# A change to a kernel

A Trainium2 kernel in raw Bass for eight cores. Each change is traced through the code before it is run; then its result is given, and at the end why.

## The inputs

From the reference program:

~~~python
kernel_name = 'mk_seq_preln_d2_jaxref_1024_0c33b2'
~~~

The reference program's inputs, by name, type and shape, before any split over the cores:

~~~text
L0_attn_x: float32 [8, 2048, 1024]
L0_attn_Wqkv: float32 [3072, 1024]
L0_attn_bqkv: float32 [3072]
L0_attn_Wo: float32 [1024, 1024]
L0_attn_bo: float32 [1024]
L0_ffn_W1: float32 [4096, 1024]
L0_ffn_b1: float32 [4096]
L0_ffn_W2: float32 [1024, 4096]
L0_ffn_b2: float32 [1024]
L1_attn_Wq: float32 [1024, 256]
L1_attn_Wk: float32 [1024, 256]
L1_attn_Wv: float32 [1024, 1024]
L1_attn_Wo: float32 [1024, 1024]
L1_ffn_w_gate: int32 [3072, 1024]
L1_ffn_w_up: int32 [3072, 1024]
L1_ffn_w_down: int32 [1024, 3072]
~~~

## The kernel

This version passes the check below. Parts that the changes do not touch are left out, as marked.

~~~python
import itertools
import math
from contextlib import ExitStack
import numpy as np
import concourse.bass as bass
import concourse.mybir as mybir
from concourse.bass_utils import run_bass_kernel_spmd
F32 = mybir.dt.float32
BF16 = mybir.dt.bfloat16
I32 = mybir.dt.int32
AF = mybir.ActivationFunctionType
AL = mybir.AluOpType
AX = mybir.AxisListType
D = 1024
NFC = 8
# ... lines 16 to 30 left out
def host_prepare(inputs):
# ... lines 32 to 43 left out
    H["wo0"] = _tile_km(np.asarray(inputs["L0_attn_Wo"], f32).T)
# ... lines 45 to 50 left out
    for p in range(8):
        for aa in range(2):
            at = (p // 4) * 128 + 32 * ((p % 4) // 2 + 2 * aa) + 16 * (p % 2)
            cols[at:at + 16] = (2 * p + aa) * 16 + np.arange(16)
# ... lines 55 to 67 left out
def build_program(T=2048):
    NT = T // 512
    NTT = T // 128
# ... lines 71 to 74 left out
    NKT = T // 128
# ... lines 76 to 79 left out
    NB = 8 * NT
    nc = bass.Bass("TRN2", target_bir_lowering=False)
    st = ExitStack()
    dram = {"x": nc.dram_tensor("x", [128, NFC * T], F32, kind="ExternalInput").ap()}
    for nm, shp, dt in [
        ("wq0", [8, 128, 1024], F32), ("wk0", [8, 128, 1024], F32), ("wv0", [128, 8 * 1024], F32),
        ("bq0", [128, 8], F32), ("bk0", [128, 8], F32), ("bv0", [128, 8], F32),
        ("wo0", [128, 8 * 1024], F32), ("bo0", [128, 8], F32),
# ... lines 88 to 93 left out
    ]:
        dram[nm] = nc.dram_tensor(nm, shp, dt, kind="ExternalInput").ap()
    dram["out"] = nc.dram_tensor("out", [128, NFC * T], F32, kind="ExternalOutput").ap()
    dram["w1b"] = nc.dram_tensor("w1b", [NFC, 128, FF], BF16, kind="Internal").ap()
    dram["w2b"] = nc.dram_tensor("w2b", [NK0, 128, D], BF16, kind="Internal").ap()
    dram["den"] = nc.dram_tensor("den", [NB, 1024], F32, kind="Internal").ap()
    dram["rden"] = nc.dram_tensor("rden", [NB, 1024], F32, kind="Internal").ap()
    def sem(name):
        return st.enter_context(nc.semaphore(name))
# ... lines 103 to 130 left out
    X = sbuf("X", [128, NFC * T], F32)
    xo = nc.sbuf_base - 4 * NFC * T
    def at(name, cols, dt, off):
        return nc.alloc_sbuf_tensor_at(name, [128, cols], dt, offset=xo + off)
# ... lines 135 to 142 stand in the diff
    TU = [at(f"TU{i}", 1024, F32, R_TU + 4096 * i) for i in range(3)]
    RB = [at(f"RB{i}", 512, F32, R_RB + 2048 * i) for i in range(2)]
    WSL = [at(f"WSL{i}", 1024, F32, R_WSL + 4096 * i) for i in range(3)]
# ... lines 146 to 149 left out
    WQP = [at(f"WQP{i}", 1024, BF16, R_WP + 2048 * i) for i in range(2)]
    WKP = [at(f"WKP{i}", 1024, BF16, R_WP + 4096 + 2048 * i) for i in range(2)]
    WV = [at(f"WV{i}", 8 * 512, BF16, R_WV + 8192 * i) for i in range(2)]
    WO0 = at("WO0", 8 * 1024, BF16, R_WV)
    XB = [at(f"XB{i}", NFC * 512, BF16, R_Y + i * 8192) for i in range(NT)]
# ... lines 155 to 160 left out
    XL = [at(f"XL{i}", NFC * 512, BF16, R_XL + 8192 * i) for i in range(NT)]
# ... lines 162 to 172 left out
    VW = NTT * 1040
    V1 = at("V1", VW, BF16, R_Y)
    K1 = at("K1", 2 * T, BF16, R_TU)
    Q1 = [at(f"Q1{i}", 4 * 512, BF16, R_TU + 8192 + 4096 * i) for i in range(NT)]
    Y1 = [at(f"Y1{i}", 8 * 512, BF16, (R_XL, R_XL + 8192, R_WP, R_WP + 8192)[i]) for i in range(NT)]
# ... lines 178 to 187 left out
    HH = [at(f"HH{i}", 1024, BF16, 2048 * i + (R_Y if i < 16 else R_TU - 32768 if i < 20
                                              else R_WV + 8192 - 40960)) for i in range(NK1)]
    WGS = [at(f"WGS{i}", NFC * 512, BF16, (R_TU + 12288, R_TU + 20480)[i]) for i in range(2)]
# ... lines 191 to 197 stand in the diff
        return XLN0[:, c * T + t0: c * T + t0 + n]
    d_b = sem("d_b")
    d_bv = sem("d_bv")
    d_x = [sem(f"d_x{i}") for i in range(NT)]
    d_wqk = [sem("d_wqk0"), sem("d_wqk1")]
    d_wv = [sem("d_wv0"), sem("d_wv1")]
# ... lines 204 to 221 left out
    def ev_q(e, dst, px, pr):
        return e.tensor_scalar(dst, px, 0.125, BQ8[:, pr:pr + 1], AL.mult, AL.add)
    def ev_k(e, dst, px, pr):
        return e.tensor_scalar_add(dst, px, BK[:, pr:pr + 1])
    def ev_v(tt, hf):
        return v5[:, tt, 4 * hf:4 * hf + 4, 0:3:2, :]
    def bound(e):
        e.drain()
        e.reduce_max(NRED[:, 8:9], NRED[:, 0:4], axis=AX.X)
        e.reduce_max(NRED[:, 9:10], NRED[:, 4:8], axis=AX.X)
# ... lines 232 to 235 left out
    def load_pair(e, pr):
        e.dma_start(WKP[pr % 2][:, :], dram["wk0"][pr]).then_inc(d_wqk[pr % 2], 16)
        e.dma_start(WQP[pr % 2][:, :], dram["wq0"][pr]).then_inc(d_wqk[pr % 2], 16)
    def load_v(e, hf):
        e.dma_start(WV[hf].rearrange("p (c f) -> p c f", f=512),
                    dram["wv0"].rearrange("p (c f) -> p c f", f=1024)[:, :, hf * 512:(hf + 1) * 512]
                    ).then_inc(d_wv[hf], 16)
    with ExitStack() as ps:
# ... lines 244 to 247 left out
        def start_pool(e):
            xv = dram["x"].rearrange("p (c t) -> p c t", c=NFC)
            def load_x(tc):
                e.dma_start(XB[tc].rearrange("p (c t) -> p c t", c=NFC),
# ... lines 252 to 259 stand in the diff
            load_x(3)
            e.wait_ge(d_x[2], 16)
            load_pair(e, 1)
            e.wait_ge(d_x[3], 16)
# ... lines 264 to 278 left out
        def start_pe(e):
            def stats(tc):
                e.wait_ge(d_x[tc], 16)
# ... lines 282 to 292 left out
            def keys(tc):
                e.wait_ge(l_app, tc + 1)
                if tc == 0:
                    e.wait_ge(d_wqk[0], 32)
                for w, WB in enumerate((WKP[0], WQP[0])):
                    if tc > 0:
                        e.wait_ge(ak_ev, 2 * tc - 1 + w)
                    for c in range(NFC):
                        i = e.matmul(PKQ[:, w * 512:(w + 1) * 512], WB[:, c * 128:(c + 1) * 128],
                                     x0s(c, tc * 512, 512), start=(c == 0), stop=(c == NFC - 1))
                    i.then_inc(ak_mm, 1)
            def values(t0, t1):
                for tt in range(t0, t1):
                    if tt == 0:
                        e.wait_ge(d_wv[0], 16)
                    if tt >= 2:
                        e.wait_ge(av_ev, tt - 1)
                    for c in range(NFC):
                        i = e.matmul(PV0[:, (tt % 2) * 512:(tt % 2) * 512 + 512],
                                     x0s(c, tt * 128, 128), WV[0][:, c * 512:(c + 1) * 512],
                                     start=(c == 0), stop=(c == NFC - 1))
                    i.then_inc(av_mm, 1)
            def squares(tc):
# ... lines 316 to 319 left out
                for w, (SRC, PN) in enumerate(((KS, PM), (QS, PE2))):
# ... lines 321 to 327 left out
            values(0, 4)
# ... lines 329 to 331 left out
            values(4, 6)
            keys(2)
            squares(0)
            values(6, 7)
            keys(3)
            squares(1)
            values(7, 8)
            squares(2)
            values(8, 9)
            squares(3)
            values(9, 13)
            e.wait_ge(g_mx, 1)
            e.matmul(PKQ[:, 0:2], ONES_F[:, :], MX2[:, :], start=True, stop=True).then_inc(ag_mm, 1)
            values(13, 16)
        def start_act(e):
            def values(t0, t1):
                for tt in range(t0, t1):
                    e.wait_ge(av_mm, tt + 1)
                    e.activation(ev_v(tt, 0),
                                 PV0[:, (tt % 2) * 512:(tt % 2) * 512 + 512].rearrange(
                                     "p (r g d) -> p r g d", r=4, g=2),
                                 AF.Copy).then_inc(av_ev, 1)
# ... lines 354 to 370 left out
            values(0, 4)
# ... lines 372 to 374 left out
            values(4, 5)
            factors(3)
            values(5, 13)
            e.wait_ge(g_mx, 2)
            e.activation(NRED[:, 10:11], NRED[:, 10:11], AF.Ln)
            values(13, 16)
            e.drain()
        def start_dve(e):
# ... lines 383 to 392 left out
            e.memset(v5[:, :, :, 1, :], 1.0)
            def square(tc):
                e.wait_ge(d_x[tc], 16)
# ... lines 396 to 398 left out
            def evict(tc, w):
                c0 = tc * 512
                e.wait_ge(ak_mm, 2 * tc + 1 + w)
                if w == 0:
                    ev_k(e, KP[0][:, c0:c0 + 512], PKQ[:, 0:512], 0).then_inc(ak_ev, 1)
                else:
                    ev_q(e, QP[0][:, c0:c0 + 512], PKQ[:, 512:1024], 0).then_inc(ak_ev, 1)
            def squares(tc):
                e.drain()
                for dst, src in ((KS, KP[0]), (QS, QP[0])):
                    e.tensor_mul(dst[:, tc * 512:(tc + 1) * 512], src[:, tc * 512:(tc + 1) * 512],
                                 src[:, tc * 512:(tc + 1) * 512]).then_inc(n_sq0, 1)
            def maxima(tc):
                for w, PN in enumerate((PM, PE2)):
                    e.wait_ge(an_mm, 2 * tc + 1 + w)
                    e.reduce_max(NRED[:, 4 * w + tc:4 * w + tc + 1], PN[tc % 2][:, :],
                                 axis=AX.X).then_inc(an_ev, 1)
# ... lines 416 to 462 left out
            e.reduce_max(NRED[:, 10:11], PKQ[:, 0:2], axis=AX.X)
# ... lines 464 to 471 left out
    d_st = [sem(f"d_st{i}") for i in range(3)]
    d_dn = sem("d_dn")
    d_dt = [sem("d_dt0"), sem("d_dt1")]
# ... lines 475 to 481 stand in the diff
    af_mm = sem("af_mm")
    f_ev = sem("f_ev")
    po_ev = sem("po_ev")
    s_rc = sem("s_rc")
    s_nrm = sem("s_nrm")
    t_sum = sem("t_sum")
# ... lines 488 to 534 left out
    up_mm = sem("up_mm")
    g_sil = sem("g_sil")
    g_h = sem("g_h")
# ... lines 538 to 585 stand in the diff
        w1q = dram["w1"].rearrange("c p (q f) -> c q p f", f=1024)
        w1bq = dram["w1b"].rearrange("c p (q f) -> c q p f", f=1024)
        def slab(w, s):
# ... lines 589 to 591 left out
        def norm_bufs(k):
            late = 1 if k in (8, 9) else 0
            own = 1 if k >= 8 else 0
            pool = G[late]
# ... lines 596 to 598 left out
        def cast(e, k, h):
            xv = X.rearrange("p (c t) -> p c t", c=NFC)[:, 4 * h:4 * h + 4, (k % 4) * 512:(k % 4) * 512 + 512]
# ... lines 601 to 605 left out
        def norm_pe(e, k):
            xl, sq, u, m, r, pm, pe2 = norm_bufs(k)
            e.wait_ge(y_cast, 2 * (k + 1))
            if k == 0:
                e.wait_ge(po_ev, NB)
            else:
                e.wait_ge(y_w, k)
            for c in range(NFC):
                e.matmul(pm, ONES_M[:, :], xl[:, c * 512:(c + 1) * 512],
                         start=(c == 0), stop=(c == NFC - 1))
                yield
            e.wait_ge(y_sq, 2 * (k + 1))
            for c in range(NFC):
                i = e.matmul(pe2, ONES_M[:, :], sq[:, c * 512:(c + 1) * 512],
                             start=(c == 0), stop=(c == NFC - 1))
                if c < NFC - 1:
                    yield
            i.then_inc(y_st, 1)
            yield
        def norm_act(e, k):
            xl, sq, u, m, r, pm, pe2 = norm_bufs(k)
            if k not in (8, 9):
                x_done(e, k)
                cast(e, k, 0)
                yield
                cast(e, k, 1)
                yield
# ... lines 633 to 637 left out
            yield
# ... lines 639 to 642 left out
            yield
        def norm_dve(e, k):
            xl, sq, u, m, r, pm, pe2 = norm_bufs(k)
            x3 = xl.rearrange("p (c t) -> p c t", c=NFC)
            if k in (8, 9):
                x_done(e, k)
                cast(e, k, 0)
                yield
                cast(e, k, 1)
                yield
            for h in range(2):
# ... lines 654 to 658 left out
                yield
            e.wait_ge(y_u, k + 1)
            e.tensor_sub(u[:, :], pe2, u[:, :]).then_inc(y_w, 1)
            yield
            for h in range(2):
                e.tensor_sub(x3[:, 4 * h:4 * h + 4, :], x3[:, 4 * h:4 * h + 4, :],
                             m[:, :].unsqueeze(1).broadcast_to([128, 4, 512]))
                yield
            e.drain()
            e.wait_ge(y_r, k + 1)
            for h in range(2):
                e.tensor_mul(x3[:, 4 * h:4 * h + 4, :], x3[:, 4 * h:4 * h + 4, :],
                             r[:, :].unsqueeze(1).broadcast_to([128, 4, 512])).then_inc(y_app, 1)
                yield
        def attn_pe(e):
            def scores(i):
                b, kt = divmod(i, NKT)
                pr, qc = divmod(b, NT)
# ... lines 677 to 741 stand in the diff
                    elif kind == "T":
                        e.wait_ge(t_tot, a + 1)
# ... lines 744 to 750 stand in the diff
                                m = e.matmul(px[:, fc:fc + 1],
# ... lines 752 to 775 stand in the diff
            e.activation(NRED[:, 11:12], NRED[:, 10:11], AF.Exp, scale=0.5)
            e.drain()
            e.activation(NEGC[0][:, :], NRED[:, 11:12], AF.Copy, scale=-1.0)
            e.drain()
            for i in range(NSTEP):
                b, kt = divmod(i, NKT)
                pr, qc = divmod(b, NT)
                e.wait_ge(s_s, i + 1)
                if i >= 4:
# ... lines 785 to 791 stand in the diff
                    e.activation(NRED[:, 11:12], NRED[:, 10:11], AF.Exp, scale=0.5)
                    e.drain()
                    e.activation(NEGC[(pr + 1) % 2][:, :], NRED[:, 11:12], AF.Copy, scale=-1.0)
                    e.drain()
        def attn_dve(e):
            def ternary():
                for w in range(2):
                    for s in range(32):
                        n = w * 64 + s
                        e.wait_ge(d_sl[n % 3], 16 * (n // 3 + 1))
                        e.reduce_sum(RACC[:, s:s + 1], WSL[n % 3][:, :], axis=AX.X,
                                     apply_absolute_value=True).then_inc(t_sum, 1)
                        if s == 31:
                            e.drain()
                            e.reduce_sum(RS1[:, 0:1], RACC[:, 0:32], axis=AX.X)
                            e.drain().then_inc(t_tot, 1)
                        yield
                    for s in range(32):
# ... lines 810 to 815 left out
                        yield
# ... lines 817 to 820 left out
                        yield
            tern = ternary()
            def take_out(b):
                e.wait_ge(s_pv, (b + 1) * NKT)
                e.tensor_copy(TU[b % 3][:, :], G[b % 2][:, :]).then_inc(po_ev, 1)
# ... lines 826 to 828 left out
            def normalize(b):
                pr, qc = divmod(b, NT)
                y0 = pr * T + qc * 512
                e.wait_ge(d_rb[b % 2], 32 * (b // 2 + 1))
                e.tensor_mul(Y[0:64, y0:y0 + 512], TU[b % 3][0:64, 0:512], RB[b % 2][0:64, :])
                e.tensor_mul(Y[64:128, y0:y0 + 512], TU[b % 3][64:128, 512:1024],
                             RB[b % 2][64:128, :]).then_inc(s_nrm, 1)
                e.drain()
            def take_fill(b, j):
                kind, a = FILL[b][j]
                nx = b // NT + 1
                pool = G[(b + 1) % 2]
                px = pool[:, (j % 2) * 512:(j % 2) * 512 + 512]
                e.wait_ge(af_mm, FBASE[b] + j + 1)
                if kind == "K":
                    ev_k(e, KP[nx % 2][:, a * 512:(a + 1) * 512], px, nx).then_inc(f_ev, 1)
                    if a == NT - 1:
                        e.drain()
                        e.tensor_mul(KS[:, :], KP[nx % 2][:, :], KP[nx % 2][:, :]).then_inc(n_sq, 1)
                elif kind == "Q":
                    ev_q(e, QP[nx % 2][:, a * 512:(a + 1) * 512], px, nx).then_inc(f_ev, 1)
                    if a == NT - 1:
                        e.drain()
                        e.tensor_mul(QS[:, :], QP[nx % 2][:, :], QP[nx % 2][:, :]).then_inc(n_sq, 1)
                elif kind == "V":
                    e.tensor_copy(ev_v(a, 1), px.rearrange("p (r g d) -> p r g d", r=4, g=2)
                                  ).then_inc(f_ev, 1)
                elif kind == "NK":
                    e.reduce_max(NRED[:, a:a + 1], px, axis=AX.X).then_inc(f_ev, 1)
                elif kind == "NQ":
                    e.reduce_max(NRED[:, 4 + a:5 + a], px, axis=AX.X).then_inc(f_ev, 1)
                    if a == 3:
                        bound(e)
                elif kind == "GB":
                    e.reduce_max(NRED[:, 10:11], px[:, 0:2], axis=AX.X).then_inc(f_ev, 1)
                    e.drain().then_inc(g_mx, 1)
                elif kind == "T":
                    e.tensor_scalar(THRV[:, 0:1], px[:, 0:1], 1.0 / (32 * 128.0 * 1024.0), 1e-8,
                                    AL.mult, AL.max).then_inc(f_ev, 1)
# ... lines 868 to 872 left out
                else:
                    e.tensor_add(BO2[:, :], px[:, 0:8], BO[:, :]).then_inc(f_ev, 1)
                    e.drain()
            for b in range(NB):
# ... lines 877 to 882 left out
                for j, count in enumerate(pieces_before(b)):
                    for _ in range(count):
                        next(tern, None)
                    if j < len(FILL[b]):
                        take_fill(b, j)
            for _ in tern:
                pass
# ... lines 890 to 897 stand in the diff
            take_out(NB - 1)
            normalize(NB - 3)
            reciprocals(NB - 2)
            for tc in range(NT):
                norm = norm_dve(e, tc - 1) if tc > 0 else iter(())
                for fc in range(NFC):
# ... lines 904 to 912 stand in the diff
                for _ in norm:
                    pass
        def attn_pool(e):
            e.tensor_single_scalar(HMASK[:, :], IOTA16[:, :], 0.0, AL.is_le)
            e.tensor_single_scalar(IOTA16[:, :], IOTA16[:, :], -16.0, AL.is_gt)
            e.drain()
            e.tensor_mul(HMASK[:, :], HMASK[:, :], IOTA16[:, :]).then_inc(c_msk, 1)
# ... lines 920 to 935 stand in the diff
                else:
                    m = w * 32 + r - 32
                    e.wait_ge(t_cmp, m + 1)
# ... lines 939 to 952 stand in the diff
                e.dma_start(dram["rden"][b].rearrange("(p f) -> p f", f=8), DT[b % 2][:, :]
                            ).then_inc(d_rs, 16)
                e.wait_ge(d_rs, 16 * (b + 1))
                if b >= 2:
                    e.wait_ge(s_nrm, b - 1)
# ... lines 958 to 961 left out
            for b in range(NB):
# ... lines 963 to 970 left out
            back(NB - 1)
        def wo0_pe(e):
            for g in range(NFC * NT):
                tc, fc = divmod(g, NFC)
                if tc > 0 and fc == 4:
                    for _ in norm_pe(e, tc - 1):
                        pass
                if fc == 0:
                    e.wait_ge(s_nrm, NB - NT + tc + 1)
                if g >= 4:
                    e.wait_ge(o_ev, g - 3)
                elif g == 0:
                    e.wait_ge(s_exp, NSTEP)
                for c in range(NFC):
                    m = e.matmul(S[:, (g % 4) * 512:(g % 4) * 512 + 512],
                                 WO0[:, c * 1024 + fc * 128: c * 1024 + fc * 128 + 128],
# ... lines 987 to 989 left out
        def wo0_act(e):
            for k in range(NT - 1):
                for _ in norm_act(e, k):
# ... lines 993 to 995 left out
        def ffn0_pe(e):
            for tc in range(NT):
                e.wait_ge(y_app, 2 * (tc + 1))
                for i in range(NK0):
# ... lines 1000 to 1003 left out
                    if i == 10:
                        for _ in norm_pe(e, 3 + tc):
# ... lines 1006 to 1017 left out
                for dcc in range(NFC):
# ... lines 1019 to 1022 left out
                    for k in range(NK0):
                        m = e.matmul(G[1][:, (n % 2) * 512:(n % 2) * 512 + 512],
# ... lines 1025 to 1028 left out
        def ffn0_act(e):
            for tc in range(NT):
                norm = norm_act(e, 3 + tc)
                for i in range(NK0):
# ... lines 1033 to 1036 left out
                    if i in (2, 4, 12, 14):
                        next(norm)
        def ffn0_dve(e):
            for tc in range(NT):
                for _ in norm_dve(e, 3 + tc):
                    pass
                for dcc in range(NFC):
                    n = NFC * tc + dcc
                    e.wait_ge(d_mm, n + 1)
                    e.scalar_tensor_tensor(xs(dcc, tc), G[1][:, (n % 2) * 512:(n % 2) * 512 + 512],
                                           B2[:, dcc:dcc + 1], xs(dcc, tc), AL.add, AL.add
                                           ).then_inc(d_ev, 1)
        def ffn0_sp(e):
# ... lines 1050 to 1058 left out
            e.wait_ge(f_ev, FBASE[NB])
            for n in range(3):
                load_w1(n)
            e.wait_ge(s_nrm, NB)
            load_w2(0)
            load_w2(1)
            e.wait_ge(o_mm, NFC * NT)
            load_w2(2)
            for tc in range(NT):
                for fb in range(8):
                    n = 8 * tc + fb
                    if n + 3 < 8 * NT:
                        e.wait_ge(f_mm, 4 * (n + 1))
                        load_w1(n + 3)
                for dcc in range(8):
                    n = 8 * tc + dcc
                    if n + 3 < 8 * NT:
# ... lines 1076 to 1081 left out
        def qkv1_pe(e):
            e.wait_ge(d_qk1, 32)
            for g, (tc, j) in enumerate(QKV):
                px = S[:, (g % 4) * 512:(g % 4) * 512 + 512]
                if j == 0:
                    e.wait_ge(y_app, 2 * (4 + tc + 1))
                if g == 0:
                    e.wait_ge(f_gel, NK0 * NT)
                elif g >= 4:
# ... lines 1091 to 1093 left out
                for c in range(NFC):
                    if j < 4:
                        W = (WK1, WQ1)[j % 2]
                        m = e.matmul(px, W[:, c * 256 + (j // 2) * 128: c * 256 + (j // 2) * 128 + 128],
                                     XL[tc][:, c * 512:(c + 1) * 512],
                                     start=(c == 0), stop=(c == NFC - 1))
                    else:
                        x0 = c * 512 + ((j - 4) // 2) * 128
                        m = e.matmul(px, XL[tc][:, x0:x0 + 128], WV1[j % 2][:, c * 512:(c + 1) * 512],
                                     start=(c == 0), stop=(c == NFC - 1))
                m.then_inc(j_mm, 1)
                if g == 11:
                    for _ in norm_pe(e, 7):
                        pass
        def v1_tile(tc, j):
            v0 = (4 * tc + (j - 4) // 2) * 1040 + (j % 2) * 520
            return bass.AP(V1[:, 0:64].tensor, v0, [[VW, 128], [130, 4], [66, 2], [1, 64]])
        def v1_psum(px):
            return px.rearrange("p (r g d) -> p r g d", r=4, g=2)
        def qkv1_act(e):
            norm = norm_act(e, 7)
            for g in range(0, len(QKV), 2):
                tc, j = QKV[g]
                px = S[:, (g % 4) * 512:(g % 4) * 512 + 512]
                e.wait_ge(j_mm, g + 1)
                if j < 4:
                    k0 = (j // 2) * T + tc * 512
                    e.activation(K1[:, k0:k0 + 512], px, AF.Copy).then_inc(j_act, 1)
                else:
                    e.activation(v1_tile(tc, j), v1_psum(px), AF.Copy).then_inc(j_act, 1)
                if g in (2, 4, 14, 16):
                    next(norm)
        def qkv1_dve(e):
            e.memset(V1.rearrange("p (n f) -> p n f", f=130)[:, :, 64:66], 1.0)
            e.wait_ge(c_msk, 1)
            e.reduce_sum(QM[:, :], HMASK.rearrange("p (r s) -> p s r", s=2), axis=AX.X)
# ... lines 1130 to 1134 left out
            for g in range(1, len(QKV), 2):
                tc, j = QKV[g]
                px = S[:, (g % 4) * 512:(g % 4) * 512 + 512]
                e.wait_ge(j_mm, g + 1)
                if j < 4:
                    for s in range(2):
                        q0 = (2 * s + j // 2) * 512
                        i = e.tensor_scalar_mul(Q1[tc][:, q0:q0 + 512], px, QM[:, s:s + 1])
                    i.then_inc(j_dve, 1)
                else:
                    e.tensor_copy(v1_tile(tc, j), v1_psum(px)).then_inc(j_dve, 1)
                if g in (5, 7, 15, 17, 19, 21, 23):
                    next(norm)
                elif g in (1, 3, 9, 11, 13, 25, 27, 29):
                    i, h = divmod((1, 3, 9, 11, 13, 25, 27, 29).index(g), 2)
                    e.reduce_sum(xsv[:, 4 * h:4 * h + 4, i, :],
                                 XL[i][:, 2048 * h:2048 * h + 2048].rearrange(
                                     "p (c t k) -> p c t k", c=4, t=4), axis=AX.X)
                elif g == 31:
# ... lines 1154 to 1170 left out
        BLOCK = [(i % 2, i // 2) for i in range(16)] + [(2, p) for p in range(8)] + [(3, p) for p in range(8)]
        STEP = []
        for b in range(NB):
            for kt in range(4 * BLOCK[b][0] + 4):
# ... lines 1175 to 1177 left out
        OGRP = {18: (0, [0, 1]), 19: (0, [2, 3]), 20: (0, [4, 5]), 21: (0, [6, 7]),
                22: (1, [0, 1]), 23: (1, [2, 3]), 24: (1, [4, 5]), 25: (1, [6, 7]),
                27: (2, [0, 1]), 29: (2, [2, 3]), 30: (2, [4, 5]), 31: (2, [6, 7])}
        SUMS = {26: 8, 28: 9}
        NPIECES = {22: (8, 8), 23: (8,), 24: (8,), 26: (9, 9), 27: (8, 8, 9, 9), 28: (8, 8),
                   29: (9, 9), 30: (9, 9)}
        def pieces_by(b, k):
            n = FIRST[b + 1] - FIRST[b]
            total = 8 if b < 16 else 16 if b in SUMS or b in OGRP else 0
# ... lines 1187 to 1190 left out
        def v1_weights(tt, p, aa):
            v0 = tt * 1040 + p * 130 + 2 * aa
            return V1[:, v0:v0 + 128]
        def project(e, px, tc, fc):
            for c in range(NFC):
                m = e.matmul(px, WO1[:, c * 1024 + fc * 128: c * 1024 + fc * 128 + 128],
                             Y1[tc][:, c * 512:(c + 1) * 512],
                             start=(c == 0), stop=(c == NFC - 1))
                if c < NFC - 1:
                    yield
            m.then_inc(u_mm, 1)
            yield
        def att1_pe(e):
            def scores(i):
                b, kt = STEP[i]
                qc, p = BLOCK[b]
# ... lines 1207 to 1217 left out
            def values(i):
                b, kt = STEP[i]
                qc, p = BLOCK[b]
                off = max(0, kt - 4 * qc) * 128
                if kt >= 4 * qc:
                    e.wait_ge(u_msk, 4 * b + kt - 4 * qc + 1)
                else:
                    e.wait_ge(u_sq, i + 1)
                if kt == 0 and b == 1:
                    e.wait_ge(j_prc, 1)
                if kt == 0 and 1 <= b <= 16:
                    e.wait_ge(jf_ev, b)
                if kt == 0 and b >= 2:
                    e.wait_ge(u_po, b - 1)
                    if b - 1 in OGRP:
                        tc, groups = OGRP[b - 1]
                        e.wait_ge(u_add, 8 * tc + groups[-1] + 1)
                    elif b - 1 in SUMS:
                        e.wait_ge(y_w, SUMS[b - 1] + 1)
                for aa in range(2):
                    m = e.matmul(G[b % 2][:, aa * 512 + off:(aa + 1) * 512], v1_weights(kt, p, aa),
                                 P1[i % 4][:, aa * 512 + off:(aa + 1) * 512],
                                 start=(kt == 0), stop=(kt == 4 * qc + 3))
                m.then_inc(u_pv, 1)
            def fill(b):
                pool = G[(b + 1) % 2]
                if b == 0:
                    e.wait_ge(j_xs, 1)
                    e.wait_ge(d_ev, NFC * NT)
# ... lines 1247 to 1281 left out
            for b in range(NB):
                pieces = fill(b)
                done = 0
# ... lines 1285 to 1315 left out
        def take_v1(e, b):
            tc, j = 2 + b // 8, 4 + b % 8
            e.wait_ge(jf_mm, b + 1)
            e.tensor_copy(v1_tile(tc, j), v1_psum(G[(b + 1) % 2][:, 512:1024])).then_inc(jf_ev, 1)
        def take_out1(e, b):
            qc, p = BLOCK[b]
# ... lines 1322 to 1329 left out
        def normalize1(e, b):
            qc, p = BLOCK[b]
# ... lines 1332 to 1337 left out
        def residual1(e, px, tc, fc):
            e.wait_ge(u_mm, 8 * tc + fc + 1)
            e.tensor_add(xs(fc, tc), px, xs(fc, tc)).then_inc(u_add, 1)
        def att1_dve(e):
# ... lines 1342 to 1356 left out
            for b in range(1, NB):
                qc, p = BLOCK[b]
# ... lines 1359 to 1374 left out
                pieces = list(NPIECES.get(b, ()))
# ... lines 1376 to 1419 left out
        def ffn1_pe(e):
            e.wait_ge(u_sq, len(STEP))
            for tch in range(2):
                for i in range(NGU):
# ... lines 1424 to 1436 left out
                    for W, bank, done in ((WGS[n % 2], g % 2, g_mm),
# ... lines 1438 to 1443 left out
                        m.then_inc(done, 1)
                    if g == 4:
                        e.wait_ge(u_po, NB)
                        e.wait_ge(u_nrm, NB)
                        for fc in range(NFC):
                            if fc >= 2:
                                e.wait_ge(u_add, 24 + fc - 1)
# ... lines 1451 to 1456 left out
                for q in range(16):
# ... lines 1458 to 1460 left out
                    if n == 0:
                        e.wait_ge(u_add, NFC * NT)
# ... lines 1463 to 1519 left out
        def later_pool(e):
            e.wait_ge(o_mm, NFC * NT)
# ... lines 1522 to 1527 left out
            for hf in range(2):
                if hf == 1:
                    e.wait_ge(f_mm, NK0 * NT)
# ... lines 1531 to 1552 left out
            e.wait_ge(u_nrm, NB)
# ... lines 1554 to 1607 left out
def kernel(**inputs):
    T = 2048
# ... lines 1610 to 1620 left out
~~~

## The check

Each version is built for the chip and then run in the instruction-level simulator with its race detector on. The run must end, and the outputs must be finite and agree with the reference within bounds. A version can fail by a data race, a semaphore race, a deadlock, NaN or inf, wrong values, a read of memory that it has not written, or a refusal by the build. The simulator fills memory that was never written with NaN and refuses most reads of bytes that still belong to an earlier tile.

## Change 1, to the kernel above

~~~diff
--- before.py
+++ after.py
@@ -135,8 +135,8 @@
     R_Y, R_XL, R_P, R_TU, R_RB = 65536, 98816, 131584, 139776, 152064
     R_WSL, R_TMP, R_WTB, R_QS, R_WP, R_WV = 156160, 168448, 170496, 176640, 184832, 193024
     V0 = at("V0", NTT * 8 * 192, BF16, 0)
-    QP = [at(f"QP{i}", T, BF16, 49152 + 4096 * i) for i in range(2)]
-    KP = [at(f"KP{i}", T, BF16, 57344 + 4096 * i) for i in range(2)]
+    QP = [at(f"QP{i}", T, BF16, 49152 + 8192 * i) for i in range(2)]
+    KP = [at(f"KP{i}", T, BF16, 53248 + 8192 * i) for i in range(2)]
     Y = at("Y0", NFC * T, BF16, R_Y)
     XLN0 = at("XLN0", NFC * T, BF16, R_XL)
     P = [at(f"P{i}", 1024, BF16, R_P + 2048 * i) for i in range(4)]
@@ -191,7 +191,7 @@
     WUS = [at(f"WUS{i}", NFC * 512, BF16, R_WP + 8192 * i) for i in range(2)]
     WU0 = at("WU0", NFC * 512, BF16, R_XL + 3 * 8192)
     WDS = [at(f"WDS{i}", NK1 * 128, BF16, (R_TMP, R_QS)[i]) for i in range(2)]
-    v5 = V0.rearrange("p (t r g d) -> p t r g d", t=NTT, r=8, g=3)
+    v5 = V0.rearrange("p (r t g d) -> p t r g d", t=NTT, r=8, g=3)
     def xs(c, tc):
         return X[:, c * T + tc * 512: c * T + tc * 512 + 512]
     def x0s(c, t0, n):
@@ -252,8 +252,8 @@
                             xv[:, :, tc * 512:(tc + 1) * 512]).then_inc(d_x[tc], 16)
             load_x(0)
             load_pair(e, 0)
+            e.wait_ge(d_x[0], 16)
             load_x(1)
-            e.wait_ge(d_x[0], 16)
             load_v(e, 0)
             load_x(2)
             e.wait_ge(d_x[1], 16)
@@ -475,7 +475,8 @@
     d_rs = sem("d_rs")
     d_rb = [sem("d_rb0"), sem("d_rb1")]
     d_wo0 = sem("d_wo0")
-    d_xr = [sem(f"d_xr{i}") for i in range(NT)]
+    d_xe = sem("d_xe")
+    d_xr = [sem(f"d_xr{i}") for i in range(4)]
     s_s = sem("s_s")
     s_exp = sem("s_exp")
     s_pv = sem("s_pv")
@@ -538,48 +539,52 @@
     n_mm = sem("n_mm")
     n_add = sem("n_add")
     NSTEP = NB * NKT
+    XEARLY = {6: [(c, h) for c in range(4) for h in range(2)],
+              7: [(c, h) for c in (4, 6) for h in range(2)]}
+    XLATE = [(5, 0, 512), (7, 0, 512), (5, 512, T), (7, 512, T)]
     FILL = []
     nv = 0
     for b in range(NB):
         pr, qc = divmod(b, NT)
         row = []
         if pr < 7:
-            row = [[("K", 0), ("K", 1), ("K", 2)], [("K", 3), ("Q", 0), ("Q", 1)],
-                   [("NK", 0), ("Q", 2), ("NK", 1), ("Q", 3), ("NK", 2), ("NK", 3)],
-                   [("NQ", 0), ("NQ", 1), ("NQ", 2), ("NQ", 3), ("GB", 0)]][qc]
+            row = [[("K", 0), ("K", 1), ("K", 2), ("K", 3)], [("Q", 0), ("Q", 1)],
+                   [("NK", 0), ("NK", 1), ("NK", 2), ("NK", 3), ("Q", 2), ("Q", 3)],
+                   [("NQ", 0), ("NQ", 1), ("NQ", 2), ("NQ", 3)]][qc]
+        if pr < 4 and qc % 2 == 1:
+            row += [("V", nv), ("V", nv + 1)]
+            nv += 2
+        if pr < 7 and qc == 3:
+            row.append(("GB", 0))
         if b in (7, 23):
             row = [("T", b // 16)] + row
-        if pr < 4:
-            for place_v in ((), (), (5,), (1, 3, 6))[qc]:
-                row.insert(place_v, ("V", nv))
-                nv += 1
         if b == 28:
             row = [("B", 0)]
         FILL.append(row)
     FBASE = [sum(len(r) for r in FILL[:b]) for b in range(NB + 1)]
-    PIECES = [(5, 5, 5, 5, 5, 5, 2, 7, 7, 7, 7, 7, 7, 7, 7, 8)[b % 16] for b in range(NB)]
+    PIECES = [(5, 5, 5, 4, 5, 5, 3, 7, 9, 8, 6, 6, 8, 8, 6, 6)[b % 16] for b in range(NB)]
     SLABS = []
     for b in range(NB):
         steps = sum(PIECES[b - b % 16:b])
         SLABS.append(64 * (b // 16) + min(steps, 32) + max(0, steps - 32) // 2)
-    SIZE = {"K": 8, "Q": 8, "V": 8, "NK": 1, "NQ": 1, "GB": 4, "T": 1, "B": 64}
+    def slots(b):
+        size = {"K": 8, "Q": 8, "V": 8, "NK": 1, "NQ": 1, "T": 1, "B": 64,
+                "GB": 1 if any(k == "V" for k, _ in FILL[b]) else 5}
+        return sum(size[k] for k, _ in FILL[b])
     def pieces_before(b):
-        kinds = [k for k, _ in FILL[b]] or ["B"]
-        has_v = "V" in kinds
+        row = FILL[b]
+        has_v = any(k == "V" for k, _ in row)
         share = []
-        for j, k in enumerate(kinds):
-            if k in ("K", "Q", "V"):
-                share.append(1 if "NQ" in kinds and j > kinds.index("NQ") + 4 else 3)
-            elif k == "NQ" and not has_v:
-                share.append({0: 3, 3: 1}.get(FILL[b][j][1], 0))
-            elif k == "GB" and not has_v:
-                share.append(3)
+        for j, (k, a) in enumerate(row):
+            if k == "V":
+                share.append((3 if row[0][0] == "Q" else 2) if row[j - 1][0] != "V" else 0)
             else:
-                share.append(1 if k == "B" else 0)
+                share.append({("K", 0): 4, ("K", 2): 3, ("Q", 0): 3 if has_v else 5, ("Q", 2): 4,
+                              ("NK", 0): 1, ("NQ", 0): 2 if has_v else 3, ("GB", 0): 1,
+                              ("B", 0): 1}.get((k, a), 0))
+        share.append({"Q": 1 if has_v else 2, "B": 0}.get(row[0][0], 1) if row else 1)
         upto = [PIECES[b] * sum(share[:j + 1]) // sum(share) for j in range(len(share))]
         return [n - m for n, m in zip(upto, [0] + upto)]
-    def fills_of(pair):
-        return FBASE[NT * pair]
     with ExitStack() as ps:
         S = psum("S", [128, 2048], F32, ps)
         G = [psum("G0", [128, 1024], F32, ps), psum("G1", [128, 1024], F32, ps)]
@@ -677,65 +682,87 @@
                 if i >= 2:
                     e.wait_ge(s_exp, i - 1)
                 if qc == 0 and kt == 0 and pr > 0:
-                    e.wait_ge(f_ev, FBASE[b - 2] + 4)
+                    e.wait_ge(f_ev, FBASE[b - 1])
                 for aa in range(2):
                     m = e.matmul(S[:, (i % 2) * 1024 + aa * 512: (i % 2) * 1024 + aa * 512 + 512],
                                  KP[pr % 2][64 * aa:64 * aa + 64, kt * 128:(kt + 1) * 128],
                                  QP[pr % 2][64 * aa:64 * aa + 64, qc * 512:(qc + 1) * 512],
                                  start=True, stop=True)
                 m.then_inc(s_s, 1)
-            def values(i):
+            def values(i, second):
                 b, kt = divmod(i, NKT)
                 pr = b // NT
                 e.wait_ge(s_exp, i + 1)
-                if kt == 0:
+                if kt == 0 and not second:
                     if b >= 2:
                         e.wait_ge(po_ev, b - 1)
                     if b >= 1:
                         e.wait_ge(f_ev, FBASE[b])
                 for aa in range(2):
-                    v0 = kt * 8 * 192 + pr * 192 + 64 * aa
+                    r = 64 * ((aa + kt + second) % 2)
+                    v0 = pr * NTT * 192 + kt * 192 + 64 * aa
+                    m = e.matmul(G[b % 2][:, aa * 512:(aa + 1) * 512], V0[r:r + 64, v0:v0 + 128],
+                                 P[i % 4][r:r + 64, aa * 512:(aa + 1) * 512],
+                                 start=(kt == 0 and not second), stop=(kt == NKT - 1 and second))
+                if second:
+                    m.then_inc(s_pv, 1)
+            def last_values(i):
+                b, kt = divmod(i, NKT)
+                e.wait_ge(s_exp, i + 1)
+                for aa in range(2):
+                    v0 = (b // NT) * NTT * 192 + kt * 192 + 64 * aa
                     m = e.matmul(G[b % 2][:, aa * 512:(aa + 1) * 512], V0[:, v0:v0 + 128],
                                  P[i % 4][:, aa * 512:(aa + 1) * 512],
-                                 start=(kt == 0), stop=(kt == NKT - 1))
+                                 start=False, stop=(kt == NKT - 1))
                 m.then_inc(s_pv, 1)
+            def project(px, kind, a, c, r, first, last):
+                if kind == "V":
+                    return e.matmul(px, x0s(c, a * 128, 128)[r:r + 64, :],
+                                    WV[1][r:r + 64, c * 512:(c + 1) * 512], start=first, stop=last)
+                return e.matmul(px, kind[r:r + 64, c * 128:(c + 1) * 128],
+                                x0s(c, a * 512, 512)[r:r + 64, :], start=first, stop=last)
             def fill(b):
                 nx = b // NT + 1
                 pool = G[(b + 1) % 2]
                 if b > 0:
                     e.wait_ge(po_ev, b)
+                has_v = any(k == "V" for k, _ in FILL[b])
                 for j, (kind, a) in enumerate(FILL[b]):
                     n = FBASE[b] + j
+                    px = pool[:, (j % 2) * 512:(j % 2) * 512 + 512]
+                    if kind in ("K", "Q", "V"):
+                        if a % 2 == 1:
+                            continue
+                        px2 = pool[:, ((j + 1) % 2) * 512:((j + 1) % 2) * 512 + 512]
+                        if j > 0:
+                            e.wait_ge(f_ev, n)
+                        if kind == "K" and a == 0:
+                            e.wait_ge(d_wqk[nx % 2], 32 * (nx // 2 + 1))
+                        if kind == "V" and a == 0:
+                            e.wait_ge(d_wv[1], 16)
+                        W = {"K": WKP[nx % 2], "Q": WQP[nx % 2], "V": "V"}[kind]
+                        for turn in range(2):
+                            for c in range(NFC):
+                                first = c == 0 and turn == 0
+                                last = c == NFC - 1 and turn == 1
+                                project(px, W, a, c, 64 * turn, first, last)
+                                m = project(px2, W, a + 1, c, 64 - 64 * turn, first, last)
+                                if not last:
+                                    yield "turn" if c == NFC - 1 else ""
+                        m.then_inc(af_mm, 2)
+                        yield "turn"
+                        continue
                     if j > 1:
                         e.wait_ge(f_ev, n - 1)
-                    px = pool[:, (j % 2) * 512:(j % 2) * 512 + 512]
-                    if kind in ("K", "Q"):
-                        WB = WKP[nx % 2] if kind == "K" else WQP[nx % 2]
-                        if kind == "K" and a == 0:
-                            e.wait_ge(d_wqk[nx % 2], 32 * (nx // 2 + 1))
-                        for c in range(NFC):
-                            m = e.matmul(px, WB[:, c * 128:(c + 1) * 128],
-                                         x0s(c, a * 512, 512), start=(c == 0), stop=(c == NFC - 1))
-                            if c < NFC - 1:
-                                yield
-                        m.then_inc(af_mm, 1)
-                    elif kind == "V":
-                        if a == 0:
-                            e.wait_ge(d_wv[1], 16)
-                        for c in range(NFC):
-                            m = e.matmul(px, x0s(c, a * 128, 128), WV[1][:, c * 512:(c + 1) * 512],
-                                         start=(c == 0), stop=(c == NFC - 1))
-                            if c < NFC - 1:
-                                yield
-                        m.then_inc(af_mm, 1)
-                    elif kind in ("NK", "NQ"):
+                    if kind in ("NK", "NQ"):
                         SRC = KS if kind == "NK" else QS
                         e.wait_ge(n_sq, 2 * nx - (1 if kind == "NK" else 0))
                         e.matmul(px, BLK[:, :], SRC[:, a * 512:(a + 1) * 512],
                                  start=True, stop=True).then_inc(af_mm, 1)
                     elif kind == "GB":
-                        for _ in range(SIZE["GB"] - 1):
-                            yield
+                        if not has_v:
+                            for _ in range(4):
+                                yield ""
                         e.wait_ge(g_mx, 2 * nx + 1)
                         e.matmul(px[:, 0:2], ONES_F[:, :], MX2[:, :],
                                  start=True, stop=True).then_inc(af_mm, 1)
@@ -744,7 +771,7 @@
                         e.matmul(px[:, 0:1], ONES_F[:, :], RS1[:, :],
                                  start=True, stop=True).then_inc(af_mm, 1)
                     else:
-                        e.wait_ge(d_wo0, 16)
+                        e.wait_ge(d_wo0, 16 * NFC)
                         e.wait_ge(d_bv, 16)
                         for fc in range(NFC):
                             for c in range(NFC):
@@ -752,24 +779,28 @@
                                              WO0[:, c * 1024 + fc * 128: c * 1024 + fc * 128 + 128],
                                              BV[:, c:c + 1], start=(c == 0), stop=(c == NFC - 1))
                                 if fc + c < 2 * NFC - 2:
-                                    yield
+                                    yield ""
                         m.then_inc(af_mm, 1)
-                    yield
+                    yield ""
             scores(0)
             scores(1)
             for b in range(NB):
                 pieces = fill(b) if FILL[b] else iter(())
-                total = sum(SIZE[k] for k, _ in FILL[b])
+                total = slots(b)
                 done = 0
                 for kt in range(NKT):
                     i = b * NKT + kt
                     if i + 2 < NSTEP:
+                        values(i, False)
                         scores(i + 2)
-                    values(i)
-                    want = min(total, max(0, total * (kt - 2) // 12))
+                        values(i, True)
+                    else:
+                        last_values(i)
+                    want = min(total, max(0, total * (kt - 1) // 11))
                     while done < want:
-                        next(pieces)
                         done += 1
+                        if next(pieces) == "turn":
+                            break
                 for _ in pieces:
                     pass
         def attn_act(e):
@@ -785,7 +816,7 @@
                     e.wait_ge(s_pv, i - 3)
                 e.activation(P[i % 4][:, :], S[:, (i % 2) * 1024:(i % 2) * 1024 + 1024], AF.Exp,
                              bias=NEGC[pr % 2][:, 0:1]).then_inc(s_exp, 1)
-                if qc == NT - 1 and kt == NKT - 1 and pr < 7:
+                if qc == NT - 1 and kt == NKT - 2 and pr < 7:
                     e.wait_ge(g_mx, 2 * (pr + 2))
                     e.activation(NRED[:, 10:11], NRED[:, 10:11], AF.Ln)
                     e.drain()
@@ -890,8 +921,10 @@
             def residual(tc, fc):
                 g = 8 * tc + fc
                 e.wait_ge(o_mm, g + 1)
-                if fc == 0:
-                    e.wait_ge(d_xr[tc], 16)
+                if g == 0:
+                    e.wait_ge(d_xe, 16 * 12)
+                elif fc in (5, 7) and tc < 2:
+                    e.wait_ge(d_xr[2 * tc + fc // 7], 16)
                 e.scalar_tensor_tensor(xs(fc, tc), S[:, (g % 4) * 512:(g % 4) * 512 + 512],
                                        BO2[:, fc:fc + 1], xs(fc, tc), AL.add, AL.add
                                        ).then_inc(o_ev, 1)
@@ -904,9 +937,9 @@
                     residual(tc, fc)
                     if (tc, fc) == (0, 3):
                         reciprocals(NB - 1)
-                    elif (tc, fc) == (0, 5):
+                    elif (tc, fc) == (0, 6):
                         normalize(NB - 2)
-                    elif (tc, fc) == (1, 2):
+                    elif (tc, fc) == (1, 4):
                         normalize(NB - 1)
                     if fc in (0, 1, 4, 5, 6, 7):
                         next(norm, None)
@@ -920,16 +953,30 @@
             def load_slab(n):
                 w, r = divmod(n, 64)
                 e.dma_start(WSL[n % 3][:, :], slab(w, r % 32)).then_inc(d_sl[n % 3], 16)
+            def load_xr(c, t0, t1, done):
+                e.dma_start(X[:, c * T + t0:c * T + t1], dram["x"][:, c * T + t0:c * T + t1]
+                            ).then_inc(done, 16)
             for n in range(3):
                 load_slab(n)
             for n in range(128):
                 for pr in range(6):
                     if n == SLABS[NT * pr]:
                         if pr > 0:
-                            e.wait_ge(af_mm, fills_of(pr))
+                            e.wait_ge(af_mm, FBASE[NT * pr - 1])
                         load_pair(e, pr + 2)
-                        if pr == 4:
-                            e.dma_start(WO0[:, :], dram["wo0"]).then_inc(d_wo0, 16)
+                if 0 <= n - SLABS[17] < NFC:
+                    c = n - SLABS[17]
+                    if c == 0:
+                        e.wait_ge(af_mm, FBASE[16])
+                    e.dma_start(WO0[:, c * 1024:(c + 1) * 1024], dram["wo0"][:, c * 1024:(c + 1) * 1024]
+                                ).then_inc(d_wo0, 16)
+                for pr in range(6, 8):
+                    j = n - SLABS[NT * pr + 1]
+                    if 0 <= j < len(XEARLY[pr]):
+                        if j == 0:
+                            e.wait_ge(s_pv, NT * NKT * pr)
+                        c, h = XEARLY[pr][j]
+                        load_xr(c, h * 1024, h * 1024 + 1024, d_xe)
                 w, r = divmod(n, 64)
                 if r < 32:
                     e.wait_ge(t_sum, w * 32 + r + 1)
@@ -939,14 +986,9 @@
                     e.dma_start(slab_b(w, m % 32), WTB[m % 3][:, :]).then_inc(d_st[m % 3], 16)
                 if n + 3 < 128:
                     load_slab(n + 3)
-            for tc in range(NT):
-                if tc == 0:
-                    e.wait_ge(s_pv, NSTEP)
-                elif tc == 2:
-                    e.wait_ge(s_nrm, NB)
-                e.dma_start(X.rearrange("p (c t) -> p c t", c=NFC)[:, :, tc * 512:(tc + 1) * 512],
-                            dram["x"].rearrange("p (c t) -> p c t", c=NFC)[
-                                :, :, tc * 512:(tc + 1) * 512]).then_inc(d_xr[tc], 16)
+            e.wait_ge(s_pv, NSTEP)
+            for j, (c, t0, t1) in enumerate(XLATE):
+                load_xr(c, t0, t1, d_xr[j])
         def attn_sp(e):
             def back(b):
                 e.wait_ge(s_rc, b + 1)
~~~

### Trace

1. Inventory in diff order.
 - QP and KP bases are interleaved, and v5 now reads V0 as (r t g d).
 - start_pool waits on d_x[0] before load_x(1).
 - d_xe is added, and d_xr has 4 entries.
 - XEARLY, XLATE and slots are new; FILL is reordered; PIECES and pieces_before are changed; SIZE and fills_of are gone.
 - PE: the scores wait moves to FBASE[b-1]; values is split into 64-row halves; last_values and project are new; K/Q/V fills are paired with `then_inc(af_mm, 2)`; "turn" breaks are added; WO0 waits for 16*8.
 - ACT: the NEGC computation moves to kt 14.
 - DVE: residual waits change, and two normalize calls move later.
 - Pool: load_pair waits, WO0 arrives in 8 DMAs, and X arrives in 12 early and 4 late DMAs.

2. V0 layout. Element (t, r, g, d) sits at r·3072 + t·192 + g·64 + d. The PE reads `pr * NTT * 192 + kt * 192 + 64 * aa`, 128 wide, so aa=1 ends at 192, inside the block. ev_v and the memset go through v5, so writers and reader agree. Total bytes stay 49152.

3. QP/KP. QP0 is at 49152, KP0 at 53248, QP1 at 57344 and KP1 at 61440, each 4096 bytes, ending at 65536 where Y begins. No overlap among these four, V0 and Y. Tensors in the left-out allocation lines are not judged.

4. start_pool. The wait is only moved earlier, and load_x(0) was already issued before it. No cycle.

5. FILL. V is added for pr<4 at qc 1 and 3, two each: 16 tiles, all even-first. At block 16 the f_ev ≥ FBASE[16] wait covers them. K0..K3 are in qc 0, Q0 and Q1 in qc 1, Q2 and Q3 in qc 2. Scores of a new pair wait for FBASE[b-1], which covers every block up to qc 2, hence Q3. n_sq reaches 2nx-1 after K3 (qc 0) and 2nx after Q3 (qc 2), before NK and NQ respectively.

6. PIECES. The first seven sum to 32, so all 32 sums of a weight precede T in blocks 7 and 23. The T share is 0, so no comparison runs before THRV is written. All sixteen sum to 96 (76 through index 12, then 8+6+6). The share list has one more entry than the row, and DVE's `if j < len(FILL[b])` handles that. An empty row gives [1] and row B gives [1, 0], so there is no division by zero.

7. Could two row tiles write one bank together in values? The Trainium skill's PSUM page warns of this collision. At kt=0 the first half has aa=0 on rows 0 (bank 0) and aa=1 on rows 64 (bank 1). Then scores runs on rows 0 and 64 into S. The second half has aa=0 on rows 64 into bank 0. That row group must first finish its score matmul, issued after the rows-0 write of bank 0, and the TensorE page says matmuls complete in program order. At kt=1 the first half has aa=0 with r = 64·(1%2) = 64, the same rows as the preceding write of bank 0. At kt=15 the second half gives r=0 for aa=0. The last two steps use all 128 rows, so they queue behind both groups. Start is set only on kt=0's first half and stop on the final half, so each bank is one group.

8. Fill turns. In turn 0, px is on rows 0 and px2 on rows 64; turn 1 swaps them. Can both turns run back to back? "turn" breaks the loop, and values, scores and values follow. Block 0, total 32: done is 2, 5, 8 (turn) at kt 2, 3, 4; 11, 14, 16 (turn) at 5 to 7; 20, 23, 24 (turn) at 8 to 10; 29, 32 at 11 and 12. The trailing `for _ in pieces` meets no matmul. Yields are 15+1 per pair, equal to the size 8+8, so no StopIteration.

9. Bank reuse in fills. A pair at j>0 waits f_ev ≥ n, so all earlier entries are evicted; at j=0 po_ev ≥ b frees both banks. In block 3, GB is j=6, bank 0, and waits FBASE+5, so V at j=4 is out. The +2 on af_mm follows px2's last matmul, and in-order completion covers px; DVE waits FBASE+j+1 for each. Is an increment of 2 legal? The overview says compute semaphores increment by 1, and no printed line shows the builder refusing 2. This remains a doubt.

10. ACT moved to kt 14. It now blocks exp(15) until GB is evicted, while the PE at kt 15 waits on that exp. Is GB issued by the end of kt 14? Block 3, total 21: done is 11 at kt 7, 12 (turn) at 8, 15, 17, 19 at 9 to 11, 20 (turn) at 12, and 21 at kt 13. Block 7, total 22: 21 (turn) at kt 12 and 22 at kt 13. Without V, totals 9 or 10 finish at kt 12. No cycle. NEGC[(pr+1)%2] is not what exp(15) reads.

11. Pool slab waits. SLABS[4]=19, [8]=35, [12]=50, [16]=64, [17]=69, [20]=83, [24]=99, [25]=104, [28]=114, [29]=118. At n=104 the wait s_pv ≥ 384 needs block 23 only; DVE needs slabs below 99 and those through 106 are issued. At n=118 s_pv ≥ 448 needs slabs below 114. WO0 at n=69..76 waits FBASE[16], after the last WV read. load_pair waits FBASE[4pr-1], after that slot's Q3 read in block 4pr-2. None closes a cycle.

12. X over live data. X chunk c covers 8192c to 8192c+8191. Chunks 0 to 3 end at 32768; V0 of pairs 0 to 5 ends at 36864 and is dead at s_pv 384. Chunk 4 ends at 40960, below 43008, the end of pair 6. Chunk 6 is exactly QP0 and KP0, last used by pair 6; scores precede values on the PE, so s_pv 448 covers them, and pair 6's squares were consumed earlier by NK and NQ. Chunks 5 and 7 wait for NSTEP. Indices: n=104..111 gives 8 DMAs and n=118..121 gives 4, total 12, matching `16 * 12`.

13. Residual. tc 0 waits d_xr[0] at fc 5 and d_xr[1] at fc 7, the two 512-column parts; tc 1 waits d_xr[2] and d_xr[3], which cover the rest through T. Each semaphore carries one DMA, and d_xe is waited only at its full sum.

14. Late normalize. s_nrm is 30 before the tail, enough for tc 0 and 1. normalize(30) after g=6 precedes tc 2's need of 31, and normalize(31) after (1,4) precedes tc 3's need of 32. PE group g needs o_ev g-3 and never waits on those earlier, so no deadlock.

15. Weighing. No fault was followed to a failure. The riskiest new access is the early X DMA into chunk 6 over QP0 and KP0, closed by `e.wait_ge(s_pv, NT * NKT * pr)` with pr=7. Next come the alternating row tiles, closed by the parity in r and by "turn". The increment of 2 and the left-out allocations leave some doubt. The forecast is a pass.

Verdict before the run: it passes the check (chance of passing: 80 in 100).

### Result

The version failed with a data race.

~~~text
PsumBankConflict: PSUM bank conflict (core 0): PE WRITE(G0) and the earlier PE WRITE(G0) both use PSUM bank 4, partitions 0-31, and nothing orders them: the earlier instruction is PE instruction #270 and engine PE is only synchronized with PE instructions through #267. PSUM collision: two Tensor Engine matmuls from different row tiles (stationary operands at SBUF partitions 0 and 64, tiling mode 64x128) write the same PSUM bank quadrant (partitions 0-127 and 0-127) without ordering. The PE array runs different row tiles of one tiling mode concurrently; on trn2 this is NRT error 1004 (PSUM_COLLISION) at 4 or more fp32 columns per matmul and silently wrong sums at 1-2 columns.
Prior Instruction I-713 :  PE Matmult out=[dt.float32@G0_set:[[1024, 128], [1, 512]]] in=[dt.bfloat16@P0_50_set:[[1024, 64], [1, 512]], dt.bfloat16@V0_43_set:[[24576, 64], [1, 128]]] start_tensor_calc=True stop_tensor_calc=False tile_size=(64, 128) tile_position=(0, 0) 
Current Instruction I-719 :  PE Matmult out=[dt.float32@G0_set:[[1024, 128], [1, 512]]] in=[dt.bfloat16@P0_50_set+65536:[[1024, 64], [1, 512]], dt.bfloat16@V0_43_set+1572864:[[24576, 64], [1, 128]]] start_tensor_calc=False stop_tensor_calc=False tile_size=(64, 128) tile_position=(64, 0) 
Prior Instruction Traceback:
  File
~~~

## Trying a fix

I-713 is the first half of step 0, aa=0: rows 0, start=True, G0 bank 4. I-719 is its second half on rows 64, same bank. Between them stand the aa=1 half and `scores(2)`. The newest completion PE has waited for is `s_exp` 1, thus scores(0), which fits #267; prior #270 is unwaited. The split of `values` into 64-row halves set this off: queue order does not separate row tiles, so step 7's reliance on program order and the intervening score fails. One repair is a completion count from the first half, awaited before the second. `fill` has the same slip between turns, but each "turn" break puts the next step's halves between them, so that wait also covers turn 0. Waiting after `scores` keeps the scores between the halves. The traceback is cut.

~~~diff
--- before.py
+++ after.py
@@ -481,4 +481,5 @@
     s_exp = sem("s_exp")
     s_pv = sem("s_pv")
+    s_half = sem("s_half")
     af_mm = sem("af_mm")
     f_ev = sem("f_ev")
@@ -699,4 +700,6 @@
                     if b >= 1:
                         e.wait_ge(f_ev, FBASE[b])
+                if second:
+                    e.wait_ge(s_half, i + 1)
                 for aa in range(2):
                     r = 64 * ((aa + kt + second) % 2)
@@ -705,6 +708,5 @@
                                  P[i % 4][r:r + 64, aa * 512:(aa + 1) * 512],
                                  start=(kt == 0 and not second), stop=(kt == NKT - 1 and second))
-                if second:
-                    m.then_inc(s_pv, 1)
+                m.then_inc(s_pv if second else s_half, 1)
             def last_values(i):
                 b, kt = divmod(i, NKT)
~~~

The increment sits on the last matmul of each first half, so the wait for i + 1 orders both banks and every earlier PE matmul, turn 0 of a fill included. The parity of r keeps the next step on the same rows. Each increment precedes its wait, so no cycle arises; the count ends at 510. Remaining risks are one more semaphore, the change to 128-row tiles in `last_values`, and a hidden fault in the early X loads or left-out allocations. Chance of passing: 82 in 100.

The patched version passed the check.

The run confirms that the checker accepts the `s_half` order; the patched version was not run on a chip. The patch cures the fault: the second half waits for a real completion. It gives up any overlap of the second half with its own first half, while `scores` still stands between them. The fill turns have no wait of their own: they lean on the "turn" break and the next step's `s_half` wait, which no run tested alone.

## Why change 1 failed

The deciding rule is on the Trainium skill's PSUM page: different row tiles may not access one PSUM bank at the same time, and software must synchronise them. Before the change, the value matmuls and the K, Q and V fills of `attn_pe` used all 128 rows, and its `scores` kept each bank of S on one row tile, so in `attn_pe` no bank was written from two row tiles.

Chip harm is unclear. A true overlap raises error 1004, but a score matmul on the same row tile precedes the second half and may keep the writes apart in practice.

The trace in hindsight. Step 7 went wrong. It asked exactly the right question, then closed it with "the TensorE page says matmuls complete in program order" and the intervening score matmul. Ordered completion does not prevent overlap: the Trainium skill's TensorE page shows tiles of different row groups starting about 4 ns apart. Listing the waits between the two halves would have shown only `s_exp` and, before the first score of a new pair, `f_ev`, both at values already met, with no semaphore raised by the first half. Its remark that the 128-row steps "queue behind both groups" cites no page, but the message limits the collision to row tiles of one tiling mode, and the patched version adds no wait before `last_values` and passes.

Step 8 treated the "turn" break as sufficient for the fills. In the failing version the break only placed other matmuls between the turns, with no wait that covered the last matmuls of turn 0. In the patched version the same break matters, because it places an `s_half` wait there. Step 15 repeated both errors when it called the alternating row tiles closed by the parity in r and by "turn".

Step 9's doubt about `m.then_inc(af_mm, 2)` is settled for the checker: the patched version keeps it.

To carry over. When a change lets two different row tiles of one tiling mode write the same quadrant of one PSUM bank, accumulating or not, look for an explicit drain between them, or for a semaphore raised by the first row tile's matmul, or by a later matmul on the same engine, and waited on, directly or through another engine's count that depends on it, before the other row tile writes that bank. Issue distance, in-order completion or a repeated wait on another engine's semaphore does not supply that ordering.
